# A change to a kernel

A Trainium2 kernel in raw Bass. Each change is traced through the code before it is run; then its result is given, and at the end why.

## The inputs

From the reference program:

~~~python
kernel_name = 'mk_gnn_resnorm_d1_gnn_r8_119b18'
_drawn_inputs = setup_inputs
def setup_inputs(seed: int=0):
    np.random.seed(seed)
    _w = jnp.asarray
    def _rec_inputs():
        import jax
        import jax.numpy as jnp
        _gk = jax.random.key(seed)
        x = -0.0003713 + 1 * jax.random.normal(jax.random.fold_in(_gk, 1), (12500, 128), jnp.float32)
        _s = jax.random.randint(jax.random.fold_in(_gk, 2), (100000,), 0, 12500, jnp.int32)
        _d = jax.random.randint(jax.random.fold_in(_gk, 3), (100000,), 0, 12500, jnp.int32)
        _loop = jnp.arange(12500, dtype=jnp.int32)
        src = jnp.concatenate([_s, _d, _loop])
        dst = jnp.concatenate([_d, _s, _loop])
        _o = jnp.argsort(dst, stable=True)
        src = src[_o]
        dst = dst[_o]
        edge_type_8 = jax.random.randint(jax.random.fold_in(_gk, 12), (212500,), 0, 8, jnp.int32)
        return (x, src, dst, edge_type_8)
    x, src, dst, edge_type_8 = _rec_inputs()
    def _L0_gnn_setup():
        import jax, jax.numpy as jnp
        import numpy as np
        N_NODES = 12500
        N_EDGES = 75000
        HID = 128
        N_ETYPES = 8
        key = jax.random.key(seed)
        ks = jax.random.split(key, 10)
        s = 1.0 / np.sqrt(HID)
        return {'h': jax.random.normal(ks[0], (N_NODES, HID), dtype=jnp.float32), 'edge_index': jax.random.randint(ks[1], (2, N_EDGES), 0, N_NODES, dtype=jnp.int64), 'edge_type': jax.random.randint(ks[2], (N_EDGES,), 0, N_ETYPES, dtype=jnp.int64), 'message_W': jax.random.uniform(ks[3], (N_ETYPES, HID, HID), jnp.float32, -s, s), 'message_b': jax.random.uniform(ks[4], (N_ETYPES, HID), jnp.float32, -s, s), 'gru_w_ih': jax.random.uniform(ks[5], (3 * HID, HID), jnp.float32, -s, s), 'gru_w_hh': jax.random.uniform(ks[6], (3 * HID, HID), jnp.float32, -s, s), 'gru_b_ih': jax.random.uniform(ks[7], (3 * HID,), jnp.float32, -s, s), 'gru_b_hh': jax.random.uniform(ks[8], (3 * HID,), jnp.float32, -s, s)}
    _L0_gnn_all = _L0_gnn_setup()
    _L0_gnn_in = {k: v for k, v in _L0_gnn_all.items() if k in ('message_W', 'message_b', 'gru_w_ih', 'gru_w_hh', 'gru_b_ih', 'gru_b_hh')}
    del _L0_gnn_all
    return {'x': x, 'src': src, 'dst': dst, 'edge_type_8': edge_type_8, 'L0_gnn_message_W': _L0_gnn_in['message_W'], 'L0_gnn_message_b': _L0_gnn_in['message_b'], 'L0_gnn_gru_w_ih': _L0_gnn_in['gru_w_ih'], 'L0_gnn_gru_w_hh': _L0_gnn_in['gru_w_hh'], 'L0_gnn_gru_b_ih': _L0_gnn_in['gru_b_ih'], 'L0_gnn_gru_b_hh': _L0_gnn_in['gru_b_hh']}
def setup_inputs(seed=0):
    import zlib
    import numpy as np
    out = dict(_drawn_inputs(seed))
    spreads = {}
    factors = {'L0_gnn_gru_b_ih': 4.308, 'L0_gnn_gru_b_hh': 5.666}
    for name, (base, spread) in spreads.items():
        noise = np.random.default_rng([zlib.crc32(name.encode()), seed]).standard_normal(out[name].shape)
        drawn = base * np.exp(spread * noise) if base else spread * noise
        out[name] = jnp.asarray(drawn.astype(out[name].dtype))
    for name, factor in factors.items():
        out[name] = (out[name] * factor).astype(out[name].dtype)
    return out
~~~

## The kernel

This version passes the check below. Parts that the changes do not touch are left out, as marked.

~~~python
from contextlib import ExitStack
import concourse.bass as bass
from concourse import mybir
P = 128
F32 = mybir.dt.float32
BF16 = mybir.dt.bfloat16
I32 = mybir.dt.int32
ALU = mybir.AluOpType
ACT = mybir.ActivationFunctionType
AX = mybir.AxisListType.X
EPS = 1e-5
NEWTON = 3
def gnn_kernel(nc, x, src, dst, etype, w_msg, b_msg, w_ih, w_hh, b_ih, b_hh, out):
    ds = bass.ds
    NODES, HID = x.shape
# ... lines 16 to 18 left out
    NODE_TILES = -(-NODES // P)
    ROUND = -(-TILES // NODE_TILES)
    GROUPS = (6, 6, 5)
    START = (0, 6, 12)
    SPAN = 16
    WINDOW = 64
    LAG = 2
    LAST = TILES - (NODE_TILES - 1) * ROUND
    LAST_GROUPS = 2
    assert sum(GROUPS) == ROUND and LAST == GROUPS[0] + GROUPS[1] and HID == P
    BLOCKS = -(-TILES // P)
# ... lines 30 to 34 left out
    NODE_LAST = NODES - (NODE_TILES - 1) * P
    GATE = 3 * HID
# ... lines 37 to 39 left out
    PARTS = 3
    acc = nc.dram_tensor("message_rows", (ACC_ROWS, HID), F32, kind="Internal").ap()
    ctx = ExitStack()
    with ctx:
        def sb(name, shape, dt=F32):
            return ctx.enter_context(nc.sbuf_tensor(name, shape, dt))
        def pb(name):
            return ctx.enter_context(nc.psum_tensor(name, [P, 512], F32))
        def sem(name):
            return ctx.enter_context(nc.semaphore(name))
        dst_rows = sb("dst_rows", [P, BLOCKS, P], I32)
        src_rows = sb("src_rows", [P, BLOCKS, P], I32)
        type_rows = sb("type_rows", [P, BLOCKS, P], I32)
        src_f = sb("src_f", [P, BLOCKS, P])
# ... lines 54 to 59 left out
        first_dst = sb("first_dst", [1, ROW], I32)
        offset = sb("offset", [1, ROW], I32)
        round_dst = sb("round_dst", [NODE_TILES, ROUND], I32)
        round_off = sb("round_off", [NODE_TILES, ROUND])
        round_rise = sb("round_rise", [NODE_TILES, ROUND])
        bound = sb("bound", [1, NODE_TILES], I32)
# ... lines 66 to 70 left out
        fits = sb("fits", [1, 1], I32)
        ident = sb("ident", [P, P])
        ones = sb("ones", [P, P])
        row0 = sb("row0", [P, P])
        earlier = sb("earlier", [P, P])
        iota_i = sb("iota_i", [P, SPAN], I32)
        iota_f = sb("iota_f", [P, SPAN])
        spare_i = sb("spare_i", [P, 1], I32)
        spare_f = sb("spare_f", [P, 1])
        w_type = sb("w_type", [P, TYPES, HID])
        b_type = sb("b_type", [P, HID])
        b_wide = sb("b_wide", [P, TYPES * HID])
        w_ih_rows = sb("w_ih_rows", [P, 3, HID])
        w_hh_rows = sb("w_hh_rows", [P, 3, HID])
        w_ih_T = sb("w_ih_T", [P, GATE])
        w_hh_T = sb("w_hh_T", [P, GATE])
        bi_row = sb("bi_row", [1, GATE])
        bh_row = sb("bh_row", [1, GATE])
# ... lines 89 to 91 left out
        bias_parts = sb("bias_parts", [P, 512], BF16)
        rows012 = sb("rows012", [P, P], BF16)
        zeros_f = sb("zeros_f", [P, 512])
        idx = sb("idx", [P, ROUND], I32)
        rows = sb("rows", [P, ROUND, HID])
        rest = [sb(f"rest{c}", [P, n, HID]) for c, n in enumerate(GROUPS)]
        parts = [sb(f"parts{c}", [P, n, PARTS, HID], BF16) for c, n in enumerate(GROUPS)]
        node_mask = [sb(f"node_mask{c}", [P, n, SPAN], BF16) for c, n in enumerate(GROUPS)]
        type_mask = [sb(f"type_mask{c}", [P, n, P], BF16) for c, n in enumerate(GROUPS)]
        onehot = [sb(f"onehot{c}", [P, n, SPAN, TYPES], BF16) for c, n in enumerate(GROUPS)]
# ... lines 102 to 127 stand in the diff
        g_idx = sb("g_idx", [P, 1], I32)
        g_col = sb("g_col", [P, 1])
        g_wide = g_square[0]
        g_types = sb("g_types", [P, TYPES])
        g_rows = sb("g_rows", [P, HID])
# ... lines 133 to 138 left out
        g_row = sb("g_row", [P, 1], I32)
        g_msg = g_square[4]
        g_sum = g_square[5]
        g_acc = sb("g_acc", [P, HID])
# ... lines 143 to 150 stand in the diff
        src_in = sem("src_in")
        type_in = sem("type_in")
        weights_in = sem("weights_in")
        consts = sem("consts")
# ... lines 155 to 158 left out
        src0_turned = sem("src0_turned")
# ... lines 160 to 169 left out
        turned_copied = sem("turned_copied")
        bad_ready = sem("bad_ready")
        bad_summed = sem("bad_summed")
        fits_ready = sem("fits_ready")
        gathered = [sem(f"gathered{k}") for k in range(ROUND)]
        hi_ready = [sem(f"hi_ready{c}") for c in range(3)]
        rest_ready = [sem(f"rest_ready{c}") for c in range(3)]
# ... lines 177 to 182 left out
        tiles_done = [sem(f"tiles_done{c}") for c in range(3)]
        sums_read = [sem(f"sums_read{c}") for c in range(3)]
        sums_copied = [sem(f"sums_copied{c}") for c in range(3)]
        applied = sem("applied")
# ... lines 187 to 192 stand in the diff
        messages_copied = sem("messages_copied")
        gates_ready = sem("gates_ready")
        rz_ready = sem("rz_ready")
        rh_ready = sem("rh_ready")
        pre_ready = sem("pre_ready")
        n_ready = sem("n_ready")
        d_ready = sem("d_ready")
        zd_ready = sem("zd_ready")
        h_ready = sem("h_ready")
        y_ready = sem("y_ready")
        stats_ready = sem("stats_ready")
        mv_ready = sem("mv_ready")
        root_step = [sem(f"root_step{n}") for n in range(3 + 3 * NEWTON)]
        out_ready = sem("out_ready")
        out_stored = sem("out_stored")
# ... lines 208 to 221 left out
        g_added = sem("g_added")
        g_acc_in = sem("g_acc_in")
        g_acc_turned = sem("g_acc_turned")
# ... lines 225 to 230 stand in the diff
        def load_flag(engine):
            engine.wait_ge(fits_ready, 1)
            return nc.values_load(fits[0:1, 0:1], engines=[engine.engine], min_val=0, max_val=1,
# ... lines 234 to 239 stand in the diff
            for r in range(LAG + 2):
                body(r, False)
            with engine.Fori(LAG + 2, NODE_TILES - 2) as r:
# ... lines 243 to 249 left out
        def wait_used(engine, semaphore, count):
            if not (isinstance(count, int) and count == 0):
                engine.wait_ge(semaphore, count)
        @block.sync
        def _(sp):
            def load_rows(tile, values, done):
                whole = (BLOCKS - 1) * P * P
                sp.dma_start(tile[:, 1:BLOCKS - 1, :],
                             values[P * P:whole].rearrange("(b p e) -> p b e", p=P, e=P)).then_inc(done, 16)
                sp.dma_start(tile[0:FULL, BLOCKS - 1, :],
                             values[whole:whole + FULL * P].rearrange("(p e) -> p e", e=P)).then_inc(done, 16)
                sp.dma_start(tile[FULL:FULL + 1, BLOCKS - 1, 0:REST],
                             values[EDGES - REST:EDGES].rearrange("(p e) -> p e", p=1)).then_inc(done, 16)
            sp.dma_start(src_rows[:, 0, :], src[0:P * P].rearrange("(p e) -> p e", e=P)).then_inc(src0_in, 16)
            sp.dma_start(dst_rows[:, 0, :], dst[0:P * P].rearrange("(p e) -> p e", e=P)).then_inc(dst_in, 16)
            sp.wait_ge(filled, N_FILLED)
            load_rows(dst_rows, dst, dst_in)
            load_rows(src_rows, src, src_in)
            sp.dma_start(type_rows[:, 0, :], etype[0:P * P].rearrange("(p e) -> p e", e=P)).then_inc(type_in, 16)
            load_rows(type_rows, etype, type_in)
            sp.wait_ge(zeroed, N_ZEROED)
            sp.dma_start(w_ih_rows[:, :, :], w_ih.rearrange("(a p) h -> p a h", p=P)).then_inc(weights_in, 16)
            sp.dma_start(w_hh_rows[:, :, :], w_hh.rearrange("(a p) h -> p a h", p=P)).then_inc(weights_in, 16)
            sp.dma_start(w_type[:, :, :], w_msg.rearrange("t h d -> h t d")).then_inc(weights_in, 16)
            sp.dma_start(b_type[0:TYPES, :], b_msg).then_inc(weights_in, 16)
# ... lines 275 to 287 stand in the diff
                    sp.dma_start(bias_parts[n:n + 1, :], bias_part[n][0:1, :]).then_inc(bias_in, 16)
# ... lines 289 to 308 stand in the diff
            nc.gpsimd.memset(ones[:], 1.0).then_inc(consts, 1)
            nc.gpsimd.iota(iota_i[:], pattern=[[1, SPAN]], base=0, channel_multiplier=0).then_inc(consts, 1)
            nc.gpsimd.iota(bound[:], pattern=[[P, NODE_TILES]], base=-P * (LAG - 1),
# ... lines 312 to 314 left out
            nc.gpsimd.affine_select(out=ident[:], in_=ident[:], compare_op=ALU.not_equal, fill=1.0, base=0,
# ... lines 316 to 318 left out
            def gather_group(due, c):
                pool.wait_ge(idx_ready[c], due)
                for k in range(START[c], START[c] + GROUPS[c]):
                    nc.gpsimd.indirect_dma_start(
                        out=rows[:, k, :], out_offset=None, in_=x[:, :],
                        in_offset=bass.IndirectOffsetOnAxis(ap=idx[:, k:k + 1], axis=0),
                    ).then_inc(gathered[k], 16)
            nc.gpsimd.memset(messages_T[:, 0:ZERO_A], 0.0).then_inc(messages_zero, 1)
# ... lines 327 to 329 left out
            with pool.If(flag):
                with pool.Fori(2, NODE_TILES) as due:
                    for c in range(3):
                        pool.wait_ge(fits_ready, 1)
# ... lines 334 to 336 left out
            with pool.Else():
                pool.wait_ge(messages_zero, N_MESSAGES_ZERO)
                nc.gpsimd.dma_start(acc.rearrange("(p r) d -> p (r d)", p=P), messages_T[:, :]).then_inc(g_added, 16)
                pool.wait_ge(g_added, 16)
                with pool.Fori(1, TILES + 1) as due:
                    pool.wait_ge(fits_ready, 1)
# ... lines 343 to 347 left out
                    pool.wait_ge(fits_ready, 1)
                    pool.wait_ge(g_sum_copied, due)
                    nc.gpsimd.indirect_dma_start(
                        out=acc[:, :], out_offset=bass.IndirectOffsetOnAxis(ap=g_row[:, 0:1], axis=0),
                        in_=g_sum[:, :], in_offset=None, compute_op=ALU.add,
                    ).then_inc(g_added, 16)
                    pool.wait_ge(g_added, (due + 1) * 16)
        @block.scalar
        def _(act):
            act.wait_ge(src0_in, 16)
# ... lines 358 to 364 stand in the diff
                act.dma_start(first_dst[0:1, 0:TILES],
                              dst[0:EDGES:P].rearrange("(p e) -> p e", p=1)).then_inc(first_in, 16)
                lot = (NODE_TILES - 2) * ROUND * P
# ... lines 368 to 374 left out
            nc.scalar.activation(src_f[:, 1:BLOCKS, :], src_rows[:, 1:BLOCKS, :], ACT.Copy).then_inc(src_f_ready, 1)
            def next_indices(r, c):
                a = r * ROUND + START[c]
                nc.scalar.activation(idx[:, START[c]:START[c] + GROUPS[c]], src_T[:, ds(a, GROUPS[c])],
                                     ACT.Copy).then_inc(idx_ready[c], 1)
            def hi_part(r, c):
                for k in range(START[c], START[c] + GROUPS[c]):
                    act.wait_ge(gathered[k], (r + 1) * 16)
                wait_used(act, tiles_done[c], r)
                nc.scalar.activation(parts[c][:, :, 0, :], rows[:, START[c]:START[c] + GROUPS[c], :],
                                     ACT.Copy).then_inc(hi_ready[c], 1)
            def mid_part(r, c, more):
                act.wait_ge(rest_ready[c], r + 1)
                nc.scalar.activation(parts[c][:, :, 1, :], rest[c][:, :, :], ACT.Copy).then_inc(mid_ready[c], 1)
                if more:
                    next_indices(r + 1, c)
            def copy_turned(first, last):
                for n in range(first, last):
                    a, b0, nb = TURNS[n]
                    act.wait_ge(turned, n + 1)
                    nc.scalar.activation((src_T, rel_T, type_T)[a][:, b0 * P:(b0 + nb) * P],
                                         agg[n % 3][:, 0:nb * P], ACT.Copy).then_inc(turned_copied, 1)
# ... lines 397 to 399 left out
            nc.scalar.activation(type_f[:, :, :], type_rows[:, :, :], ACT.Copy).then_inc(type_f_ready, 1)
            hi_part(0, 0)
            copy_turned(per_index, per_index + 2)
            act.wait_ge(turned_copied, 1)
            mid_part(0, 0, True)
# ... lines 405 to 411 stand in the diff
            nc.scalar.activation(messages_T[:, ZERO_A:ZERO_B].rearrange("p (n w) -> p n w", w=P),
                                 zeros_f[:, 0:P].unsqueeze(1).broadcast_to([P, (ZERO_B - ZERO_A) // P, P]),
                                 ACT.Copy).then_inc(messages_zero, 1)
            def zero_banks(c):
                nc.scalar.activation(agg[c][:, :], zeros_f[:, :], ACT.Copy)
                return nc.scalar.activation(cnt[c % 2][:, 0:WINDOW], zeros_f[:, 0:WINDOW], ACT.Copy)
            def copy_sums(r, c):
                act.wait_ge(tiles_done[c], r + 1)
                wait_used(act, applied, r)
                nc.scalar.activation(sums[:, :, c, :],
                                     agg[c][:, :].rearrange("p (n t) -> p t n", t=TYPES), ACT.Copy)
                nc.scalar.activation(counts[:, c, :], cnt[c % 2][:, 0:WINDOW], ACT.Copy).then_inc(sums_read[c], 1)
# ... lines 424 to 443 stand in the diff
                finish_rz(j)
                finish_n(j)
            def round_(r, last):
                def more(c):
                    return not last and (c < LAST_GROUPS or not isinstance(r, int) or r + 1 < NODE_TILES - 1)
# ... lines 449 to 453 left out
                if since(r, LAG + 1):
                    finish_rz(r - LAG - 1)
                if since(r, 1):
                    mid_part(r, 1, more(1))
                if since(r, LAG + 1):
                    finish_n(r - LAG - 1)
# ... lines 460 to 463 left out
                if since(r, LAG):
                    finish_copies(r - LAG, (added, r))
                if not last:
                    mid_part(r, 2, more(2))
                if since(r, LAG):
                    keep_x(r - LAG)
            flag = load_flag(act)
            with act.If(flag):
                act.wait_ge(turned_copied, len(TURNS))
                zero_banks(0)
                zero_banks(1)
                nc.scalar.activation(agg[2][:, :], zeros_f[:, :], ACT.Copy).then_inc(banks_zero, 1)
# ... lines 476 to 483 stand in the diff
                    act.wait_ge(g_turned, n + 1)
                    nc.scalar.activation(g_dst_T[:, n * 512:n * 512 + nb * P], agg[n % 3][:, 0:nb * P],
                                         ACT.Copy).then_inc(g_turned_copied, 1)
                with act.Fori(0, TILES) as i:
                    act.wait_ge(g_xt_ready, i + 1)
                    nc.scalar.activation(g_rows_T[:, :], agg[0][:, 0:P], ACT.Copy).then_inc(g_xt_copied, 1)
                    act.wait_ge(g_sum_ready, i + 1)
                    nc.scalar.activation(g_sum[:, :], msg[:, 0:HID], ACT.Copy).then_inc(g_sum_copied, 1)
                with act.Fori(0, NODE_TILES) as j:
                    act.wait_ge(g_acc_turned, j + 1)
                    nc.scalar.activation(messages_T[:, ds(j * P, P)], agg[0][:, 0:P], ACT.Copy).then_inc(g_acc_copied, 1)
                each_node_tile(act, lambda j: finish(j, (g_acc_copied, NODE_TILES)))
        @block.vector
        def _(dve):
            steps = [0]
            def step(ins):
# ... lines 500 to 510 left out
            nc.vector.memset(bias_parts[:], 0.0).then_inc(zeroed, 1)
# ... lines 512 to 514 left out
            step(nc.vector.memset(row0[:], 0.0))
            nc.vector.memset(row0[0:1, :], 1.0).then_inc(zeroed, 1)
            step(nc.vector.memset(rows012[:], 0.0))
            nc.vector.memset(rows012[0:PARTS, :], 1.0).then_inc(zeroed, 1)
            step(nc.vector.memset(extremes[:], 0.0))
            nc.vector.memset(messages_T[:, ZERO_B:ACC_ROWS], 0.0).then_inc(messages_zero, 1)
            def check_spans():
                dve.wait_ge(dst_in, 64)
                nc.vector.tensor_tensor(rel_f[:, :, :], dst_rows[:, :, :],
                                        dst_rows[:, :, 0:1].broadcast_to([P, BLOCKS, P]), ALU.subtract).then_inc(rel_ready, 1)
# ... lines 525 to 531 left out
                step(last)
                nc.vector.tensor_scalar(bad[:, 0:3], extremes[:, 0:3], float(SPAN - 1), None, ALU.is_gt)
# ... lines 534 to 552 left out
            def decide():
                dve.wait_ge(bad_summed, 1)
                step(nc.vector.tensor_reduce(bad_sum[0:1, 0:1], cnt[0][0:1, 0:10], AX, ALU.add))
                nc.vector.tensor_scalar(fits[0:1, 0:1], bad_sum[0:1, 0:1], 0.5, None, ALU.is_lt).then_inc(fits_ready, 1)
# ... lines 557 to 563 left out
            def split_bias():
# ... lines 565 to 574 left out
                bias_step(nc.vector.tensor_tensor(bias_rest[0:1, :], gate_bias[0:1, :], bias_part[0][0:1, :], ALU.subtract))
                bias_step(nc.vector.tensor_copy(bias_part[1][0:1, :], bias_rest[0:1, :]))
                nc.vector.tensor_tensor(bias_part[2][0:1, :], bias_rest[0:1, :], bias_part[1][0:1, :],
                                        ALU.subtract).then_inc(bias_split, 1)
            def rest_part(r, c):
                dve.wait_ge(hi_ready[c], r + 1)
                wait_used(dve, lo_ready[c], r)
                nc.vector.tensor_tensor(rest[c][:, :, :], rows[:, START[c]:START[c] + GROUPS[c], :],
                                        parts[c][:, :, 0, :], ALU.subtract).then_inc(rest_ready[c], 1)
            def lo_part(r, c):
                dve.wait_ge(mid_ready[c], r + 1)
                nc.vector.tensor_tensor(parts[c][:, :, 2, :], rest[c][:, :, :],
                                        parts[c][:, :, 1, :], ALU.subtract).then_inc(lo_ready[c], 1)
# ... lines 588 to 593 left out
            step(nc.vector.tensor_copy(spare_f[:, :], spare_i[:, :]))
# ... lines 595 to 597 left out
            def masks(r, c):
                n, a = GROUPS[c], r * ROUND + START[c]
                wait_used(dve, tiles_done[c], r)
                nc.vector.tensor_tensor(
                    node_mask[c][:, :, :], rel_T[:, ds(a, n)].unsqueeze(2).broadcast_to([P, n, SPAN]),
                    iota_f[:, :].unsqueeze(1).broadcast_to([P, n, SPAN]), ALU.is_equal).then_inc(node_mask_ready[c], 1)
                nc.vector.tensor_tensor(
                    type_mask[c][:, :, 0:TYPES], type_T[:, ds(a, n)].unsqueeze(2).broadcast_to([P, n, TYPES]),
# ... lines 606 to 609 left out
                nc.vector.tensor_tensor(
                    onehot[c][:, :, :, :], node_mask[c][:, :, :].unsqueeze(3).broadcast_to([P, n, SPAN, TYPES]),
                    type_mask[c][:, :, 0:TYPES].unsqueeze(2).broadcast_to([P, n, SPAN, TYPES]),
                    ALU.mult).then_inc(onehot_ready[c], 1)
            def add_messages(r, groups=3):
                nodes = [nc.values_load(first_dst[0:1, ds(r * ROUND + START[c], 1)], engines=[dve.engine],
                                        min_val=0, max_val=NODES - 1,
                                        skip_runtime_bounds_check_because="a dst of a real edge")
                         for c in range(groups)]
                dve.wait_ge(applied, r + 1)
                for c, node in enumerate(nodes):
                    ins = nc.vector.tensor_tensor(messages_T[:, ds(node, WINDOW)], messages_T[:, ds(node, WINDOW)],
                                                  msg[:, c * WINDOW:(c + 1) * WINDOW], ALU.add)
                    if c < groups - 1:
# ... lines 624 to 670 stand in the diff
            def round_(r, last):
                if since(r, 1):
                    rest_part(r, 0)
                    masks(r, 1)
                    lo_part(r, 0)
                    rest_part(r, 1)
                if since(r, LAG + 1):
                    finish_pre(r - LAG - 1)
# ... lines 679 to 682 left out
                if since(r, 1):
                    add_messages(r - 1)
                if since(r, LAG + 1):
                    finish_out(r - LAG - 1)
# ... lines 687 to 693 left out
            with dve.If(flag):
                dve.wait_ge(turned_copied, len(TURNS))
                for c in range(3):
# ... lines 697 to 707 stand in the diff
                split_bias()
                dve.wait_ge(g_turned_copied, 4)
                STEPS = 6 + TYPES
                with dve.Fori(0, TILES) as i:
# ... lines 712 to 717 left out
                    nc.vector.tensor_copy(g_idx[:, :], src_T[:, ds(i, 1)]).then_inc(g_idx_ready, 1)
                    g(nc.vector.tensor_copy(g_col[:, :], g_dst_T[:, ds(i, 1)]))
                    nc.vector.tensor_copy(g_wide[:, :], g_col[:, 0:1].broadcast_to([P, P])).then_inc(g_wide_ready, 1)
                    g(nc.vector.tensor_tensor(g_types[:, :], type_T[:, ds(i, 1)].broadcast_to([P, TYPES]),
                                              iota_f[:, 0:TYPES], ALU.is_equal))
                    dve.wait_ge(g_xt_ready, i + 1)
                    g(nc.vector.tensor_scalar(g_same[:, :], agg[1][:, 0:P], g_col[:, 0:1], None, ALU.is_equal))
                    g(nc.vector.tensor_tensor(g_before[:, :], g_same[:, :], earlier[:, :], ALU.mult))
                    g(nc.vector.tensor_reduce(g_n[:, :], g_before[:, :], AX, ALU.add))
                    nc.vector.tensor_scalar(g_first[:, :], g_n[:, :], 0.5, None, ALU.is_lt)
                    g(nc.vector.tensor_tensor(g_rise[:, :], g_col[:, :], spare_f[:, :], ALU.subtract))
                    nc.vector.scalar_tensor_tensor(out=g_row[:, :], in0=g_rise[:, :], scalar=g_first[:, 0:1],
                                                   in1=spare_f[:, :], op0=ALU.mult, op1=ALU.add)
                    dve.wait_ge(g_prod_ready, i + 1)
                    g(nc.vector.tensor_scalar(g_msg[:, :], agg[2][:, 0:HID], g_types[:, 0:1], None, ALU.mult))
                    for t in range(1, TYPES):
                        bank = agg[2] if t < 4 else cnt[0]
                        ins = nc.vector.scalar_tensor_tensor(
                            out=g_msg[:, :], in0=bank[:, t % 4 * HID:(t % 4 + 1) * HID], scalar=g_types[:, t:t + 1],
                            in1=g_msg[:, :], op0=ALU.mult, op1=ALU.add)
# ... lines 738 to 740 left out
                    assert done[0] + 1 == STEPS
                    dve.wait_ge(g_step, (i + 1) * STEPS)
                    nc.vector.tensor_copy(g_types[:, 0:1], g_n[:, 0:1]).then_inc(g_msg_ready, 1)
                each_node_tile(dve, finish)
        @block.tensor
# ... lines 746 to 752 stand in the diff
                pe.wait_ge((src_f_ready, rel_ready, type_f_ready)[a], 1)
                for b in range(nb):
                    last = nc.tensor.transpose(agg[n % 3][:, b * P:(b + 1) * P],
                                               (src_f, rel_f, type_f)[a][:, b0 + b, :], ident[:, :])
                last.then_inc(turned, 1)
                if n == 3:
# ... lines 759 to 765 stand in the diff
            pe.wait_ge(turned_copied, len(TURNS) + 2)
            pe.wait_ge(zeroed, N_ZEROED)
            pe.wait_ge(offset_ready, 1)
            def sum_tiles(r, c):
                n, a = GROUPS[c], r * ROUND + START[c]
                counts_bank = cnt[c % 2]
                _, offs = nc.values_load_multi_w_load_instructions(
                    offset[0:1, ds(a, n)], engines=[pe.engine], min_val=0, max_val=WINDOW - SPAN,
                    skip_runtime_bounds_check_because="checked on the chip before this path is taken")
                if isinstance(r, int) and r == 0:
# ... lines 776 to 784 left out
                for k in range(n):
                    nc.tensor.matmul(counts_bank[:, ds(offs[k], SPAN)], type_mask[c][:, k, :], node_mask[c][:, k, :],
                                     start=False, stop=True, skip_group_check=True)
                    for part in range(PARTS):
                        last = nc.tensor.matmul(agg[c][:, ds(offs[k] * TYPES, SPAN * TYPES)],
                                                parts[c][:, k, part, :],
# ... lines 791 to 793 left out
            def apply_weights(r, groups=3):
                pe.wait_ge(sums_copied[groups - 1], r + 1)
                wait_used(pe, added, r)
                out_cols = msg[:, 0:groups * WINDOW]
                nc.tensor.matmul(out_cols, b_type[:, :], counts[:, 0:groups, :].rearrange("p c n -> p (c n)"),
                                 start=True, stop=False)
                for t in range(TYPES):
                    last = nc.tensor.matmul(out_cols, w_type[:, t, :], sums[:, t, 0:groups, :].rearrange("p c n -> p (c n)"),
# ... lines 802 to 820 stand in the diff
            def round_(r, last):
                if since(r, 1):
                    apply_weights(r - 1)
                if since(r, LAG):
                    turn_x(r - LAG)
# ... lines 826 to 829 left out
                if since(r, LAG):
                    make_gates(r - LAG)
            flag = load_flag(pe)
# ... lines 833 to 840 stand in the diff
                    if n == 3:
                        pe.wait_ge(g_turned_copied, 1)
                    for b in range(4 * n, min(4 * n + 4, BLOCKS)):
                        last = nc.tensor.transpose(agg[n % 3][:, (b % 4) * P:(b % 4 + 1) * P], rel_f[:, b, :], ident[:, :])
                    last.then_inc(g_turned, 1)
                pe.wait_ge(g_turned_copied, 4)
                with pe.Fori(0, TILES) as i:
                    pe.wait_ge(g_wide_ready, i + 1)
                    nc.tensor.transpose(agg[1][:, 0:P], g_wide[:, :], ident[:, :])
                    pe.wait_ge(g_gathered, (i + 1) * 16)
                    nc.tensor.transpose(agg[0][:, 0:P], g_rows[:, :], ident[:, :]).then_inc(g_xt_ready, 1)
                    pe.wait_ge(g_xt_copied, i + 1)
                    for h, bank in enumerate((agg[2], cnt[0])):
                        cols = slice(h * 4 * HID, (h + 1) * 4 * HID)
                        nc.tensor.matmul(bank[:, :], row0[:, :], b_wide[:, cols], start=True, stop=False)
                        last = nc.tensor.matmul(bank[:, :], g_rows_T[:, :],
# ... lines 857 to 860 left out
                    nc.tensor.matmul(msg[:, 0:HID], g_same[:, :], g_msg[:, :], start=True, stop=True).then_inc(g_sum_ready, 1)
                def turn_acc(j):
                    pe.wait_ge(g_acc_in, (j + 1) * 16)
                    wait_used(pe, g_acc_copied, j)
                    nc.tensor.transpose(agg[0][:, 0:P], g_acc[:, :], ident[:, :]).then_inc(g_acc_turned, 1)
                each_node_tile(pe, turn_acc)
                pe.wait_ge(g_acc_copied, NODE_TILES)
                each_node_tile(pe, finish)
# ... lines 869 to 885 left out
~~~

## The check

Each version is built for the chip and then run in the instruction-level simulator with its race detector on. The run must end, and the outputs must be finite and agree with the reference within bounds. A version can fail by a data race, a semaphore race, a deadlock, NaN or inf, wrong values, a read of memory that it has not written, or a refusal by the build. The simulator fills memory that was never written with NaN and refuses most reads of bytes that still belong to an earlier tile.

## Change 1, to the kernel above

~~~diff
--- before.py
+++ after.py
@@ -102,26 +102,33 @@
         sums = sb("sums", [P, TYPES, 3, WINDOW])
         counts = sb("counts", [P, 3, WINDOW])
         messages_T = sb("messages_T", [P, ACC_ROWS])
-        x_next = sb("x_next", [P, HID])
-        x_tile = sb("x_tile", [P, HID])
-        x_T = sb("x_T", [P, P])
-        messages = sb("messages", [P, P])
-        rz = sb("rz", [P, 2 * HID])
-        t_rh = sb("t_rh", [P, HID])
-        t_pre = sb("t_pre", [P, HID])
-        t_n = sb("t_n", [P, HID])
-        t_d = sb("t_d", [P, HID])
-        t_zd = sb("t_zd", [P, HID])
-        t_h = sb("t_h", [P, HID])
-        t_y = sb("t_y", [P, HID])
-        stats = sb("stats", [P, nc.vector.BN_STATS_DIM])
-        mean_var = sb("mean_var", [P, nc.vector.BN_AGGR_DIM])
-        var_eps = sb("var_eps", [P, 1])
-        half_bits = sb("half_bits", [P, 1], I32)
-        root_a = sb("root_a", [P, 1])
-        root_b = sb("root_b", [P, 1])
-        rstd = sb("rstd", [P, 1])
-        out_tile = sb("out_tile", [P, HID])
+        def squares(tile, n):
+            return [tile[:, k * P:(k + 1) * P] for k in range(n)]
+        free = (squares(rows[:, START[2]:, :].rearrange("p n d -> p (n d)"), GROUPS[2])
+                + squares(rest[2][:, :, :].rearrange("p n d -> p (n d)"), GROUPS[2])
+                + squares(parts[2][:, :, :, :].rearrange("p n a d -> p (n a d)").bitcast(F32), 3))
+        x_next = [sb("x_next", [P, HID]), free[0]]
+        x_tile = [sb("x_tile", [P, HID]), free[0]]
+        x_T = [sb("x_T", [P, P]), free[1]]
+        messages = [sb("messages", [P, P]), free[2]]
+        out_tile = [sb("out_tile", [P, HID]), free[3]]
+        t_y = [sb("t_y", [P, HID]), free[4]]
+        rz = [sb("rz", [P, 2 * HID]), rest[2][:, 0:2, :].rearrange("p n d -> p (n d)")]
+        t_rh = [sb("t_rh", [P, HID]), free[7]]
+        t_pre = [sb("t_pre", [P, HID]), free[8]]
+        t_n = [sb("t_n", [P, HID]), free[9]]
+        t_d = [sb("t_d", [P, HID]), free[10]]
+        t_zd = [sb("t_zd", [P, HID]), free[11]]
+        t_h = [sb("t_h", [P, HID]), free[12]]
+        def two(name, cols, dt=F32):
+            return [sb(f"{name}{s}", [P, cols], dt) for s in range(2)]
+        stats = two("stats", nc.vector.BN_STATS_DIM)
+        mean_var = two("mean_var", nc.vector.BN_AGGR_DIM)
+        var_eps = two("var_eps", 1)
+        half_bits = two("half_bits", 1, I32)
+        root_a = two("root_a", 1)
+        root_b = two("root_b", 1)
+        rstd = two("rstd", 1)
         g_dst_T = src_f[:, :, :].rearrange("p b e -> p (b e)")
         g_square = [onehot[c][:, :, :, :].rearrange("p n s t -> p (n s t)").bitcast(F32)[:, k * P:(k + 1) * P]
                     for c in range(2) for k in range(3)]
@@ -143,8 +150,8 @@
         agg = [pb(f"agg{c}") for c in range(3)]
         cnt = [pb(f"cnt{c}") for c in range(2)]
         msg = pb("msg")
-        gates = pb("gates")
-        xt = pb("xt")
+        gates = [pb("gates"), agg[2]]
+        xt = [pb("xt"), cnt[1]]
         filled = sem("filled")
         dst_in = sem("dst_in")
         first_in = sem("first_in")
@@ -187,6 +194,7 @@
         window_added = [sem(f"window_added{c}") for c in range(2)]
         added = sem("added")
         x_in = sem("x_in")
+        last_x_in = sem("last_x_in")
         x_kept = sem("x_kept")
         xt_ready = sem("xt_ready")
         xt_copied = sem("xt_copied")
@@ -225,6 +233,8 @@
         g_acc_copied = sem("g_acc_copied")
         block = ctx.enter_context(nc.Block())
         TURNS = [(a, b0, min(4, BLOCKS - b0)) for a in range(3) for b0 in range(0, BLOCKS, 4)]
+        PAIR = (NODE_TILES - 2, NODE_TILES - 1)
+        assert LAG == 2
         N_FILLED = 5
         N_CONSTS = 6
         N_ZEROED = 5
@@ -234,6 +244,8 @@
                                   skip_runtime_bounds_check_because="it is a product of comparisons")
         def groups_of(last):
             return range(LAST_GROUPS if last else 3)
+        def of(j):
+            return int(isinstance(j, int) and j == NODE_TILES - 1)
         def since(r, first):
             return not isinstance(r, int) or r >= first
         def each_round(engine, body):
@@ -275,13 +287,13 @@
             sp.dma_start(b_wide[0:1, :], b_msg.rearrange("(o t) d -> o (t d)", o=1)).then_inc(weights_in, 16)
             sp.dma_start(bi_row[0:1, :], b_ih.rearrange("(o n) -> o n", o=1)).then_inc(weights_in, 16)
             sp.dma_start(bh_row[0:1, :], b_hh.rearrange("(o n) -> o n", o=1)).then_inc(weights_in, 16)
-            def load_x(j, n=P):
-                wait_used(sp, x_kept, j)
-                sp.dma_start(x_next[0:n, :], x[ds(j * P, n), :]).then_inc(x_in, 16)
-            def store_out(j, n=P):
+            def load_x(j, n=P, own=False):
+                wait_used(sp, x_kept, 0 if own else j)
+                sp.dma_start(x_next[own][0:n, :], x[ds(j * P, n), :]).then_inc(last_x_in if own else x_in, 16)
+            def store_out(j, n=P, own=False):
                 sp.wait_ge(out_ready, j + 1)
-                sp.dma_start(out[ds(j * P, n), :], out_tile[0:n, :]).then_inc(out_stored, 16)
-            def node_tiles():
+                sp.dma_start(out[ds(j * P, n), :], out_tile[own][0:n, :]).then_inc(out_stored, 16)
+            def node_tiles(own):
                 load_x(0)
                 sp.wait_ge(bias_split, 1)
                 for n in range(PARTS):
@@ -289,20 +301,22 @@
                 with sp.Fori(0, NODE_TILES - 2) as j:
                     load_x(j + 1)
                     store_out(j)
-                load_x(NODE_TILES - 1, NODE_LAST)
+                if own:
+                    sp.wait_ge(rest_ready[2], NODE_TILES - 1)
+                load_x(NODE_TILES - 1, NODE_LAST, own)
                 store_out(NODE_TILES - 2)
-                store_out(NODE_TILES - 1, NODE_LAST)
+                store_out(NODE_TILES - 1, NODE_LAST, own)
                 sp.wait_ge(out_stored, 16 * NODE_TILES)
             flag = load_flag(sp)
             with sp.If(flag):
-                node_tiles()
+                node_tiles(own=True)
             with sp.Else():
                 sp.wait_ge(g_added, 16 * (TILES + 1))
                 def load_acc(j):
                     wait_used(sp, g_acc_copied, j)
                     sp.dma_start(g_acc[:, :], acc[ds(j * P, P), :]).then_inc(g_acc_in, 16)
                 each_node_tile(sp, load_acc)
-                node_tiles()
+                node_tiles(own=False)
         @block.gpsimd
         def _(pool):
             nc.gpsimd.memset(ident[:], 0.0).then_inc(consts, 1)
@@ -358,7 +372,7 @@
             nc.scalar.activation(src_f[:, 0, :], src_rows[:, 0, :], ACT.Copy).then_inc(src0_f_ready, 1)
             act.wait_ge(src0_turned, 1)
             for c in range(3):
-                nc.scalar.activation(idx[:, START[c]:START[c] + GROUPS[c]], xt[:, START[c]:START[c] + GROUPS[c]],
+                nc.scalar.activation(idx[:, START[c]:START[c] + GROUPS[c]], xt[0][:, START[c]:START[c] + GROUPS[c]],
                                      ACT.Copy).then_inc(idx_ready[c], 1)
             with nc.allow_non_contiguous_dma(reason="the first dst of every edge tile, once"):
                 act.wait_ge(filled, N_FILLED)
@@ -405,7 +419,7 @@
             copy_turned(per_index + 2, len(TURNS))
             hi_part(0, 1)
             act.wait_ge(turned, len(TURNS) + 2)
-            nc.scalar.activation(w_ih_T[:, :], gates[:, 0:GATE], ACT.Copy).then_inc(turned_copied, 1)
+            nc.scalar.activation(w_ih_T[:, :], gates[0][:, 0:GATE], ACT.Copy).then_inc(turned_copied, 1)
             nc.scalar.activation(w_hh_T[:, :], msg[:, 0:GATE], ACT.Copy).then_inc(turned_copied, 1)
             mid_part(0, 1, True)
             act.wait_ge(zeroed, 1)
@@ -424,20 +438,24 @@
                 act.wait_ge(sums_read[c], r + 1)
                 zero_banks(c).then_inc(sums_copied[c], 1)
             def finish_copies(j, nodes_added):
+                s = of(j)
                 act.wait_ge(xt_ready, j + 1)
-                wait_used(act, gates_ready, j)
-                nc.scalar.activation(x_T[:, :], xt[:, 0:P], ACT.Copy).then_inc(xt_copied, 1)
+                if not s:
+                    wait_used(act, gates_ready, j)
+                nc.scalar.activation(x_T[s][:, :], xt[s][:, 0:P], ACT.Copy).then_inc(xt_copied, 1)
                 act.wait_ge(*nodes_added)
-                nc.scalar.activation(messages[:, :], messages_T[:, ds(j * P, P)], ACT.Copy).then_inc(messages_copied, 1)
+                nc.scalar.activation(messages[s][:, :], messages_T[:, ds(j * P, P)], ACT.Copy).then_inc(messages_copied, 1)
             def keep_x(j):
                 wait_used(act, out_ready, j)
-                nc.scalar.activation(x_tile[:, :], x_next[:, :], ACT.Copy).then_inc(x_kept, 1)
+                nc.scalar.activation(x_tile[0][:, :], x_next[0][:, :], ACT.Copy).then_inc(x_kept, 1)
             def finish_rz(j):
+                s = of(j)
                 act.wait_ge(gates_ready, j + 1)
-                nc.scalar.activation(rz[:, :], gates[:, 0:2 * HID], ACT.Sigmoid).then_inc(rz_ready, 1)
+                nc.scalar.activation(rz[s][:, :], gates[s][:, 0:2 * HID], ACT.Sigmoid).then_inc(rz_ready, 1)
             def finish_n(j):
+                s = of(j)
                 act.wait_ge(pre_ready, j + 1)
-                nc.scalar.activation(t_n[:, :], t_pre[:, :], ACT.Tanh).then_inc(n_ready, 1)
+                nc.scalar.activation(t_n[s][:, :], t_pre[s][:, :], ACT.Tanh).then_inc(n_ready, 1)
             def finish(j, nodes_added):
                 finish_copies(j, nodes_added)
                 keep_x(j)
@@ -476,8 +494,13 @@
                 each_round(act, round_)
                 finish_rz(NODE_TILES - LAG - 1)
                 finish_n(NODE_TILES - LAG - 1)
-                for j in range(NODE_TILES - LAG, NODE_TILES):
-                    finish(j, (added, NODE_TILES))
+                for j in PAIR:
+                    finish_copies(j, (added, NODE_TILES))
+                keep_x(PAIR[0])
+                for j in PAIR:
+                    finish_rz(j)
+                for j in PAIR:
+                    finish_n(j)
             with act.Else():
                 for n in range(4):
                     nb = min(4, BLOCKS - 4 * n)
@@ -624,47 +647,75 @@
                         ins.then_inc(window_added[c], 1)
                         dve.wait_ge(window_added[c], r + 1)
                 ins.then_inc(added, 1)
-            def inverse_root(j):
-                nc.vector.tensor_scalar(var_eps[:, :], mean_var[:, 1:2], EPS, None, ALU.add).then_inc(root_step[0], 1)
-                dve.wait_ge(root_step[0], j + 1)
-                nc.vector.tensor_scalar(half_bits[:, :], var_eps[:, :].bitcast(I32), 1, None,
-                                        ALU.logical_shift_right).then_inc(root_step[1], 1)
-                dve.wait_ge(root_step[1], j + 1)
-                nc.vector.tensor_scalar(rstd[:, :].bitcast(I32), half_bits[:, :], -1.0, float(0x5F3759DF),
-                                        ALU.mult, ALU.add).then_inc(root_step[2], 1)
-                dve.wait_ge(root_step[2], j + 1)
-                for n in range(NEWTON):
-                    nc.vector.scalar_tensor_tensor(out=root_a[:, :], in0=rstd[:, :], scalar=rstd[:, 0:1], in1=var_eps[:, :],
-                                                   op0=ALU.mult, op1=ALU.mult).then_inc(root_step[3 + 3 * n], 1)
-                    dve.wait_ge(root_step[3 + 3 * n], j + 1)
-                    nc.vector.tensor_scalar(root_b[:, :], root_a[:, :], -0.5, 1.5, ALU.mult, ALU.add).then_inc(root_step[4 + 3 * n], 1)
-                    dve.wait_ge(root_step[4 + 3 * n], j + 1)
-                    nc.vector.tensor_tensor(rstd[:, :], rstd[:, :], root_b[:, :], ALU.mult).then_inc(root_step[5 + 3 * n], 1)
-                    dve.wait_ge(root_step[5 + 3 * n], j + 1)
-            def finish_pre(j):
-                dve.wait_ge(rz_ready, j + 1)
-                nc.vector.tensor_tensor(t_rh[:, :], rz[:, 0:HID], gates[:, 3 * HID:4 * HID], ALU.mult).then_inc(rh_ready, 1)
-                dve.wait_ge(rh_ready, j + 1)
-                nc.vector.tensor_tensor(t_pre[:, :], t_rh[:, :], gates[:, 2 * HID:3 * HID], ALU.add).then_inc(pre_ready, 1)
-            def finish_out(j):
-                dve.wait_ge(n_ready, j + 1)
-                nc.vector.tensor_tensor(t_d[:, :], x_tile[:, :], t_n[:, :], ALU.subtract).then_inc(d_ready, 1)
-                dve.wait_ge(d_ready, j + 1)
-                nc.vector.tensor_tensor(t_zd[:, :], t_d[:, :], rz[:, HID:2 * HID], ALU.mult).then_inc(zd_ready, 1)
-                dve.wait_ge(zd_ready, j + 1)
-                nc.vector.tensor_tensor(t_h[:, :], t_zd[:, :], t_n[:, :], ALU.add).then_inc(h_ready, 1)
-                dve.wait_ge(h_ready, j + 1)
-                nc.vector.tensor_tensor(t_y[:, :], t_h[:, :], x_tile[:, :], ALU.add).then_inc(y_ready, 1)
-                dve.wait_ge(y_ready, j + 1)
-                nc.vector.bn_stats(stats[:, :], t_y[:, :]).then_inc(stats_ready, 1)
-                dve.wait_ge(fits_ready, 1)
-                dve.wait_ge(stats_ready, j + 1)
-                nc.vector.bn_aggr(mean_var[:, :], stats[:, :]).then_inc(mv_ready, 1)
-                dve.wait_ge(mv_ready, j + 1)
-                inverse_root(j)
-                wait_used(dve, out_stored, j * 16)
-                nc.vector.tensor_scalar(out_tile[:, :], t_y[:, :], mean_var[:, 0:1], rstd[:, 0:1],
-                                        ALU.subtract, ALU.mult).then_inc(out_ready, 1)
+            def newton_start(j, step):
+                s = of(j)
+                if step == 0:
+                    return nc.vector.tensor_scalar(var_eps[s][:, :], mean_var[s][:, 1:2], EPS, None, ALU.add)
+                if step == 1:
+                    return nc.vector.tensor_scalar(half_bits[s][:, :], var_eps[s][:, :].bitcast(I32), 1, None,
+                                                   ALU.logical_shift_right)
+                return nc.vector.tensor_scalar(rstd[s][:, :].bitcast(I32), half_bits[s][:, :], -1.0, float(0x5F3759DF),
+                                               ALU.mult, ALU.add)
+            def newton_step(j, step):
+                s = of(j)
+                if step == 0:
+                    return nc.vector.scalar_tensor_tensor(out=root_a[s][:, :], in0=rstd[s][:, :], scalar=rstd[s][:, 0:1],
+                                                          in1=var_eps[s][:, :], op0=ALU.mult, op1=ALU.mult)
+                if step == 1:
+                    return nc.vector.tensor_scalar(root_b[s][:, :], root_a[s][:, :], -0.5, 1.5, ALU.mult, ALU.add)
+                return nc.vector.tensor_tensor(rstd[s][:, :], rstd[s][:, :], root_b[s][:, :], ALU.mult)
+            def inverse_root(js):
+                for n in range(3 + 3 * NEWTON):
+                    for j in js:
+                        if n > 0:
+                            dve.wait_ge(root_step[n - 1], j + 1)
+                        (newton_start if n < 3 else newton_step)(j, n % 3).then_inc(root_step[n], 1)
+            def finish_pre(*js):
+                for j in js:
+                    s = of(j)
+                    dve.wait_ge(rz_ready, j + 1)
+                    nc.vector.tensor_tensor(t_rh[s][:, :], rz[s][:, 0:HID], gates[s][:, 3 * HID:4 * HID],
+                                            ALU.mult).then_inc(rh_ready, 1)
+                for j in js:
+                    s = of(j)
+                    dve.wait_ge(rh_ready, j + 1)
+                    nc.vector.tensor_tensor(t_pre[s][:, :], t_rh[s][:, :], gates[s][:, 2 * HID:3 * HID],
+                                            ALU.add).then_inc(pre_ready, 1)
+            def finish_out(*js):
+                for j in js:
+                    s = of(j)
+                    dve.wait_ge(n_ready, j + 1)
+                    nc.vector.tensor_tensor(t_d[s][:, :], x_tile[s][:, :], t_n[s][:, :], ALU.subtract).then_inc(d_ready, 1)
+                for j in js:
+                    s = of(j)
+                    dve.wait_ge(d_ready, j + 1)
+                    nc.vector.tensor_tensor(t_zd[s][:, :], t_d[s][:, :], rz[s][:, HID:2 * HID], ALU.mult).then_inc(zd_ready, 1)
+                for j in js:
+                    s = of(j)
+                    dve.wait_ge(zd_ready, j + 1)
+                    nc.vector.tensor_tensor(t_h[s][:, :], t_zd[s][:, :], t_n[s][:, :], ALU.add).then_inc(h_ready, 1)
+                for j in js:
+                    s = of(j)
+                    dve.wait_ge(h_ready, j + 1)
+                    nc.vector.tensor_tensor(t_y[s][:, :], t_h[s][:, :], x_tile[s][:, :], ALU.add).then_inc(y_ready, 1)
+                for j in js:
+                    s = of(j)
+                    dve.wait_ge(y_ready, j + 1)
+                    nc.vector.bn_stats(stats[s][:, :], t_y[s][:, :]).then_inc(stats_ready, 1)
+                for j in js:
+                    s = of(j)
+                    dve.wait_ge(fits_ready, 1)
+                    dve.wait_ge(stats_ready, j + 1)
+                    nc.vector.bn_aggr(mean_var[s][:, :], stats[s][:, :]).then_inc(mv_ready, 1)
+                dve.wait_ge(mv_ready, js[-1] + 1)
+                inverse_root(js)
+                for j in js:
+                    s = of(j)
+                    dve.wait_ge(root_step[2 + 3 * NEWTON], j + 1)
+                    if not s:
+                        wait_used(dve, out_stored, j * 16)
+                    nc.vector.tensor_scalar(out_tile[s][:, :], t_y[s][:, :], mean_var[s][:, 0:1], rstd[s][:, 0:1],
+                                            ALU.subtract, ALU.mult).then_inc(out_ready, 1)
             def finish(j):
                 finish_pre(j)
                 finish_out(j)
@@ -697,11 +748,11 @@
                     masks(0, c)
                 dve.wait_ge(messages_zero, N_MESSAGES_ZERO)
                 each_round(dve, round_)
-                add_messages(NODE_TILES - 1, LAST_GROUPS)
                 finish_pre(NODE_TILES - LAG - 1)
                 finish_out(NODE_TILES - LAG - 1)
-                for j in range(NODE_TILES - LAG, NODE_TILES):
-                    finish(j)
+                add_messages(NODE_TILES - 1, LAST_GROUPS)
+                finish_pre(*PAIR)
+                finish_out(*PAIR)
             with dve.Else():
                 dve.wait_ge(turned_copied, len(TURNS))
                 nc.vector.tensor_copy(rel_f[:, :, :], dst_rows[:, :, :]).then_inc(g_dst_f, 1)
@@ -746,7 +797,7 @@
         def _(pe):
             pe.wait_ge(consts, N_CONSTS)
             pe.wait_ge(src0_f_ready, 1)
-            nc.tensor.transpose(xt[:, 0:P], src_f[:, 0, :], ident[:, :]).then_inc(src0_turned, 1)
+            nc.tensor.transpose(xt[0][:, 0:P], src_f[:, 0, :], ident[:, :]).then_inc(src0_turned, 1)
             for n, (a, b0, nb) in enumerate(TURNS):
                 if n >= 3:
                     pe.wait_ge(turned_copied, n - 2)
@@ -759,7 +810,7 @@
                     pe.wait_ge(bad_ready, 1)
                     nc.tensor.matmul(cnt[0][:, 0:10], ones[:, :], bad[:, :], start=True, stop=True).then_inc(bad_summed, 1)
             pe.wait_ge(weights_in, 7 * 16)
-            for bank, w in ((gates, w_ih_rows), (msg, w_hh_rows)):
+            for bank, w in ((gates[0], w_ih_rows), (msg, w_hh_rows)):
                 for a in range(3):
                     last = nc.tensor.transpose(bank[:, a * P:(a + 1) * P], w[:, a, :], ident[:, :])
                 last.then_inc(turned, 1)
@@ -802,19 +853,26 @@
                                             start=False, stop=t == TYPES - 1)
                 last.then_inc(applied, 1)
             def turn_x(j):
-                pe.wait_ge(x_in, (j + 1) * 16)
-                wait_used(pe, xt_copied, j)
-                nc.tensor.transpose(xt[:, 0:P], x_next[:, :], ident[:, :]).then_inc(xt_ready, 1)
+                s = of(j)
+                if s:
+                    pe.wait_ge(last_x_in, 16)
+                else:
+                    pe.wait_ge(x_in, (j + 1) * 16)
+                    wait_used(pe, xt_copied, j)
+                nc.tensor.transpose(xt[s][:, 0:P], x_next[s][:, :], ident[:, :]).then_inc(xt_ready, 1)
             def make_gates(j):
-                wait_used(pe, pre_ready, j)
+                s = of(j)
+                if not s:
+                    wait_used(pe, pre_ready, j)
                 if isinstance(j, int) and j == 0:
                     pe.wait_ge(bias_in, PARTS * 16)
-                nc.tensor.matmul(gates[:, :], rows012[:, :], bias_parts[:, :], start=True, stop=False)
+                out_cols = gates[s]
+                nc.tensor.matmul(out_cols[:, :], rows012[:, :], bias_parts[:, :], start=True, stop=False)
                 pe.wait_ge(xt_copied, j + 1)
-                nc.tensor.matmul(gates[:, 0:2 * HID], x_T[:, :], w_hh_T[:, 0:2 * HID], start=False, stop=False)
-                nc.tensor.matmul(gates[:, 3 * HID:4 * HID], x_T[:, :], w_hh_T[:, 2 * HID:GATE], start=False, stop=False)
+                nc.tensor.matmul(out_cols[:, 0:2 * HID], x_T[s][:, :], w_hh_T[:, 0:2 * HID], start=False, stop=False)
+                nc.tensor.matmul(out_cols[:, 3 * HID:4 * HID], x_T[s][:, :], w_hh_T[:, 2 * HID:GATE], start=False, stop=False)
                 pe.wait_ge(messages_copied, j + 1)
-                nc.tensor.matmul(gates[:, 0:GATE], messages[:, :], w_ih_T[:, :], start=False, stop=True).then_inc(gates_ready, 1)
+                nc.tensor.matmul(out_cols[:, 0:GATE], messages[s][:, :], w_ih_T[:, :], start=False, stop=True).then_inc(gates_ready, 1)
             def finish(j):
                 turn_x(j)
                 make_gates(j)
@@ -833,8 +891,10 @@
             with pe.If(flag):
                 each_round(pe, round_)
                 apply_weights(NODE_TILES - 1, LAST_GROUPS)
-                for j in range(NODE_TILES - LAG, NODE_TILES):
-                    finish(j)
+                for j in PAIR:
+                    turn_x(j)
+                for j in PAIR:
+                    make_gates(j)
             with pe.Else():
                 pe.wait_ge(g_dst_f, 1)
                 for n in range(4):
~~~

### Trace

1. Hunks in order.
- Buffers: finishing buffers become pairs. Side 0 is a tensor, side 1 a view of group 2's `rows`, `rest[2]` or `parts[2]`. Statistics get two small tensors each.
- PSUM: `gates` = own bank and `agg[2]`; `xt` = own bank and `cnt[1]`.
- New semaphore `last_x_in`, constant `PAIR`, helper `of(j)`.
- SP: `load_x`, `store_out` and `node_tiles` take `own`; a wait on `rest_ready[2]` is added.
- ACT: early uses become `xt[0]` and `gates[0]`; the finish functions pick side `s`; the tail is interleaved.
- DVE: root, pre and out work takes several tiles; the tail moves `add_messages(97)` after tile 95.
- PE: `turn_x` and `make_gates` pick a side; the tail turns both tiles, then makes both gates.

2. Numbers. NODES = 12500 gives NODE_TILES = 98 and NODE_LAST = 84. EDGES = 212500 gives TILES = 1661, ROUND = 17, LAST = 1661 - 97*17 = 12, so round 97 has groups 0 and 1 only. Group 2 is last used in round 96. PAIR is (96, 97).

3. Do the views overlap? `free[0..4]` are `rows[:, 12:17]`, `free[5..9]` the five squares of `rest[2]`, `free[10..12]` columns 0 to 383 of `parts[2]`, whose 5*3*128 bf16 are 960 fp32 words. `rz[1]` is `rest[2][:, 0:2, :]`, that is 5 and 6; t_rh, t_pre and t_n take 7, 8 and 9; t_d, t_zd and t_h take 10, 11 and 12. `x_next[1]` and `x_tile[1]` both being `free[0]` is consistent: `keep_x` is never called for 97 on this path. All other squares are distinct. Every slice merges contiguously and the bitcast halves an even width.

4. Can the load of tile 97 overwrite gathered rows still in use? SP runs `sp.wait_ge(rest_ready[2], NODE_TILES - 1)`, value 97. `rest_part(r, 2)` increments once for r = 0..96, as `mid_part(r, 2)` waiting for r + 1 requires, so 97 means round 96's. That instruction waited `hi_ready[2]`, whose activation had waited the full gather counts and read the same rows. Both readers and the gather writes precede the load. The pool's loop `Fori(2, NODE_TILES)` covers rounds 1 to 96; its last lines are left out, but `more(2)` is false at r = 96, so no index for round 97 is made.

5. The load fills 84 partitions, and PE turns all 128. What is in partitions 84 to 127? Gathered rows of x from round 96, finite and written. They produce output rows that `out_tile[own][0:n, :]` does not store. No NaN comes from there.

6. Remaining views. `x_T[1]`, `messages[1]`: ACT writes squares 1 and 2 after its own `mid_part(96, 2)` waited `rest_ready[2]` at 97, so both readers of rows are done. `rz[1]` over `rest[2]`: ACT waits gates_ready 98; PE got there after summing round 96's group 2, which needs the lo part, DVE's last read of `rest[2]`. The waits inside `sum_tiles` are left out, but `sums_copied[2]` at 97 follows `tiles_done[2]`. `t_d[1]` over `parts[2]`: DVE acts after n_ready 98, which descends from PE work later than the matmuls reading `parts[2]`. `t_y[1]` and `out_tile[1]` overlie rows that DVE itself read last, in `rest_part(96, 2)`; DVE's `lo_part(96, 2)` then waited `mid_ready[2]` at 97, which ACT raised after waiting `rest_ready[2]` at 97, so that read is known done.

7. PSUM. Is `cnt[1]` free at `turn_x(97)`? Group 1 of round 97 uses it (1 % 2). PE first runs `apply_weights(97, 2)`, waiting `sums_copied[1]` at 98, incremented by the `cnt` write of `zero_banks(1)`, ACT's last access there. Is `agg[2]` free at `make_gates(97)`? `apply_weights(96)` waited `sums_copied[2]` at 97, after ACT's last zeroing of `agg[2]`, and ACT is FIFO. The bias matmul covers all 512 columns with `start=True`, so the flag clears the whole bank's bits, as the Trainium skill's PSUM page states, and no stale sum remains.

8. Could two engines meet in one bank? ACT reads `gates[1]` after gates_ready 98, and DVE after rz_ready 98. While DVE reads `gates[0]` for 96, ACT may read `agg[2]`: different banks. PE writes `gates[0]` for 96 only after pre_ready 96, the last DVE read of tile 95's gates. ACT copying `cnt[1]` meets PE only in `gates[0]`. Each pair is separated.

9. Removed waits for side 0. `x_T[0]` at 96 still waits gates_ready 96, also covering `messages[0]`. `rz[0]` at 96 overwrites data of `finish_out(95)`: ACT's earlier `keep_x(96)` waits out_ready 96, which closes it. `x_tile[0]` rests on the same line. Its source was loaded before xt_ready 97, since PE waited x_in 97*16.

10. Circular wait in the tail? DVE: pre/out(95) needs rz_ready 96 from ACT, gates_ready 96 from PE in round 97, messages_copied 96, and added 97, all issued earlier. SP: out_ready 96 releases `store_out(95)`, then the load of 97. PE: apply(97) needs added 97; turn_x(96) needs x_kept 96 from round 97; turn_x(97) needs `last_x_in`; gates(96) needs pre_ready 96. ACT: both copies need xt_ready 97 and 98 and added 98, and DVE reaches `add_messages(97)` without them. finish_rz(97) needs no DVE result of 96. The graph runs to out_ready 98 and 98*16 stored.

11. Semaphore counting. x_in ends at 97*16, and the last load has its own semaphore, so two loads in flight never share one. Stores 96 and 97 can share `out_stored`; the only wait after both is the full 98*16. DVE's wait for 96*16 precedes out_ready 97, so store 96 cannot contribute. x_kept reaches 97; the greatest count waited for is 96.

12. Statistics interleave. The wait on mv_ready at `js[-1] + 1` = 98 covers both. At n >= 1 each tile waits `root_step[n-1]` at 97 or 98; these increments come from one FIFO engine in tile order. `newton_step` indices 3..11 map to n % 3 as before, and step 11 is `root_step[2 + 3 * NEWTON]`, waited before the output. Separate `rstd`, `root_a` and `root_b` keep the tiles apart. Each t_d, t_zd, t_h, t_y and stats link keeps its wait.

13. Else path. `own=False` keeps x_in and side 0. Loop registers make `of(j)` 0. The body of `each_node_tile` is left out; only an integer 97 there would differ, and dst spans average about eight nodes per tile against SPAN 16, so the If path is expected to run.

14. Operands: each DVE instruction that reads `gates` takes one PSUM input and one SBUF input starting at partition 0. The new SBUF tensors hold tens of bytes a partition.

15. Weighing: no unordered pair, cycle or unwritten read was found. The riskiest new access is the DMA of tile 97 into `rows` slot 12, closed by the `rest_ready[2]` wait at 97; next is `cnt[1]`, closed by `sums_copied[1]` at 98 in `apply_weights`. Left-out lines are the remaining doubt. The forecast is a pass.

Verdict before the run: it passes the check (chance of passing: 85 in 100).

### Result

The version passed the check.

## Why change 1 passed

A near version failed with a data race:

~~~text
PsumBankConflict: PSUM bank conflict (core 0): DVE READ(gates) and the earlier Activation READ(gates) both use PSUM bank 6, partitions 0-31, and nothing orders them: the earlier instruction is Activation instruction #102 and engine DVE is only synchronized with Activation instructions through #101.
Prior Instruction I-612 : ACT Activation out=[dt.float32@update_set:[[128, 128], [1, 128]]] in=[dt.float32@gates_set+128:[[512, 128], [1, 128]], 0, 1, 0] func=ActivationFunctionType.Sigmoid  update:S[update_ready]++1
[cut]
~~~

From that version to this one (the hunks that bear on the fault; 3 others are left out):

~~~diff
--- before.py
+++ after.py
@@ -114,6 +114,5 @@
         out_tile = [sb("out_tile", [P, HID]), free[3]]
         t_y = [sb("t_y", [P, HID]), free[4]]
-        reset = [sb("reset", [P, HID]), free[5]]
-        update = [sb("update", [P, HID]), free[6]]
+        rz = [sb("rz", [P, 2 * HID]), rest[2][:, 0:2, :].rearrange("p n d -> p (n d)")]
         t_rh = [sb("t_rh", [P, HID]), free[7]]
         t_pre = [sb("t_pre", [P, HID]), free[8]]
@@ -201,6 +201,5 @@
         messages_copied = sem("messages_copied")
         gates_ready = sem("gates_ready")
-        reset_ready = sem("reset_ready")
-        update_ready = sem("update_ready")
+        rz_ready = sem("rz_ready")
         rh_ready = sem("rh_ready")
         pre_ready = sem("pre_ready")
@@ -453,6 +452,5 @@
                 s = of(j)
                 act.wait_ge(gates_ready, j + 1)
-                nc.scalar.activation(reset[s][:, :], gates[s][:, 0:HID], ACT.Sigmoid).then_inc(reset_ready, 1)
-                nc.scalar.activation(update[s][:, :], gates[s][:, HID:2 * HID], ACT.Sigmoid).then_inc(update_ready, 1)
+                nc.scalar.activation(rz[s][:, :], gates[s][:, 0:2 * HID], ACT.Sigmoid).then_inc(rz_ready, 1)
             def finish_n(j):
                 s = of(j)
@@ -676,6 +674,6 @@
                 for j in js:
                     s = of(j)
-                    dve.wait_ge(reset_ready, j + 1)
-                    nc.vector.tensor_tensor(t_rh[s][:, :], reset[s][:, :], gates[s][:, 3 * HID:4 * HID],
+                    dve.wait_ge(rz_ready, j + 1)
+                    nc.vector.tensor_tensor(t_rh[s][:, :], rz[s][:, 0:HID], gates[s][:, 3 * HID:4 * HID],
                                             ALU.mult).then_inc(rh_ready, 1)
                 for j in js:
@@ -692,6 +690,5 @@
                     s = of(j)
                     dve.wait_ge(d_ready, j + 1)
-                    dve.wait_ge(update_ready, j + 1)
-                    nc.vector.tensor_tensor(t_zd[s][:, :], t_d[s][:, :], update[s][:, :], ALU.mult).then_inc(zd_ready, 1)
+                    nc.vector.tensor_tensor(t_zd[s][:, :], t_d[s][:, :], rz[s][:, HID:2 * HID], ALU.mult).then_inc(zd_ready, 1)
                 for j in js:
                     s = of(j)
~~~

The tightest place is `gates`, which ACT and DVE both read. By the PSUM page, two engines must not touch one bank and quadrant at once, and two reads count. `finish_rz` makes one read, `gates[s][:, 0:2 * HID]`, whose completion increments `rz_ready`. `finish_pre` issues `dve.wait_ge(rz_ready, j + 1)` before the product reading `gates[s][:, 3 * HID:4 * HID]`, so ACT has left the bank.

The near version split the sigmoid. The first half incremented `reset_ready`, and the second read `gates` from column 128 and incremented `update_ready`. DVE waited for `reset_ready` alone; its `update_ready` wait came only before `t_zd`. The message names the second half: I-612, input `gates_set+128`, incrementing `update_ready`, with DVE synchronized one ACT instruction short. The DVE read is likely the `t_rh` product; the printed part does not name it. The columns are disjoint, but the rule goes by bank.

For the added banks, `sums_copied[groups - 1]` at 98 frees `cnt[1]` and at 97 frees `agg[2]`. The DMA into `free[0]` is held by `sp.wait_ge(rest_ready[2], NODE_TILES - 1)`.

On a chip. No chip run of this version is shown, and a pass in the simulator leaves that open.

The trace in hindsight. The forecast was right. Step 8 decided it, with step 7: DVE reads `gates` after `rz_ready`, and the new banks are released before PE takes them. Step 8 has one false clause: "ACT copying `cnt[1]` meets PE only in `gates[0]`". Once `messages_copied` is 97, PE can finish tile 96's gates and issue tile 97's bias matmul into `agg[2]` before `xt_copied` reaches 98, so ACT's copy can meet that too; the banks differ, so the conclusion stands. Step 9's heading is also wrong: the `if not s:` guards drop waits only for side 1, and side 0 keeps them, as the step's own lines say. Steps 4, 6, 7 and 13 lean partly on left-out lines: the last rounds' bodies, the waits in `sum_tiles` and the body of `each_node_tile`. The pass settles the first two for the path these inputs take. In the printed lines `each_node_tile` is called only in the other path, which this pass does not settle.

To carry over. When one engine's PSUM read is split in two, or its bank is reused, check that another engine waits for the last access to the whole bank, even if both only read and the columns are disjoint.
